# Causal masking of the decay matrix D moved from a PE mask matmul to Pool affine_select after the exponential, with the related waits, constants and setup counts

A Trainium2 kernel in raw Bass, reviewed for correctness before it was run.

## The reference

~~~python
import numpy as np
import jax
import jax.numpy as jnp
def _softmax(x, axis=-1):
    return jax.nn.softmax(x, axis=axis)
def _gelu(x):
    return jax.nn.gelu(x, approximate=True)
def _silu(x):
    return jax.nn.silu(x)
def _sigmoid(x):
    return jax.nn.sigmoid(x)
def _layernorm(x, axis=-1, eps=1e-05):
    m = jnp.mean(x, axis=axis, keepdims=True)
    v = jnp.var(x, axis=axis, keepdims=True)
    return (x - m) / jnp.sqrt(v + eps)
def _scatter_add(tgt, idx, src, axis=0):
    return tgt.at[idx].add(src)
def _segment_sum(src, seg, n):
    return jax.ops.segment_sum(src, seg, n)
kernel_name = 'mk_xattn_ffn_d1_seqx_r2_2f3fee'
def setup_inputs(seed: int=0):
    np.random.seed(seed)
    _w = jnp.asarray
    def _rec_inputs():
        import jax
        import jax.numpy as jnp
        _rk = jax.random.key(seed)
        x = -0.0005207 + 1.001 * jax.random.normal(jax.random.fold_in(_rk, 1), (8, 1024, 512), jnp.float32)
        _lenS = 1024 - jax.random.randint(jax.random.fold_in(_rk, 7), (8,), 0, max(1, 1024 // 4) + 1, jnp.int32)
        _lenS2 = 1024 - jax.random.randint(jax.random.fold_in(_rk, 8), (8,), 0, max(1, 1024 // 4) + 1, jnp.int32)
        _ctx_1024P = jax.random.normal(jax.random.fold_in(_rk, 11), (8, 16, 512), jnp.float32)
        _ctx_1024c = jax.random.dirichlet(jax.random.fold_in(_rk, 511), 0.3 * jnp.ones((16,), jnp.float32), (8, 1024))
        _ctx_1024t = jnp.einsum('bsk,bkd->bsd', _ctx_1024c, _ctx_1024P)
        _ctx_1024t = _ctx_1024t * jax.lax.rsqrt(jnp.mean(jnp.square(_ctx_1024t)) + 1e-12) * 0.953939
        ctx_1024 = -0.000514642 + 1.00011 * (_ctx_1024t + 0.3 * jax.random.normal(jax.random.fold_in(_rk, 611), (8, 1024, 512), jnp.float32))
        return (x, ctx_1024)
    x, ctx_1024 = _rec_inputs()
    def _L0_xattn_setup():
        import jax, jax.numpy as jnp
        import numpy as np
        B, S, E, NH = (1, 1024, 512, 8)
        DH = E // NH
        EPS_BACKEND = 1e-06
        EPS_NORM = 1e-05
        key = jax.random.key(seed)
        ks = jax.random.split(key, 8)
        q = jax.random.normal(ks[0], (B, S, E), jnp.float32)
        k = jax.random.normal(ks[1], (B, S, E), jnp.float32)
        v = jax.random.normal(ks[2], (B, S, E), jnp.float32)
        igate_w = jax.random.normal(ks[3], (NH, 3 * E), jnp.float32) * 0.02
        igate_b = jax.random.normal(ks[4], (NH,), jnp.float32) * 0.1
        fgate_w = jax.random.normal(ks[5], (NH, 3 * E), jnp.float32) * 0.02
        fgate_b = jnp.linspace(3.0, 6.0, NH).astype(jnp.float32)
        norm_w = 1.0 + 0.1 * jax.random.normal(ks[6], (E,), jnp.float32)
        return dict(q=q, k=k, v=v, igate_w=igate_w, igate_b=igate_b, fgate_w=fgate_w, fgate_b=fgate_b, norm_w=norm_w)
    _L0_xattn_all = _L0_xattn_setup()
    _L0_xattn_in = {k: v for k, v in _L0_xattn_all.items() if k in ('igate_w', 'igate_b', 'fgate_w', 'fgate_b', 'norm_w')}
    del _L0_xattn_all
    def _L0_ffn_setup():
        import jax, jax.numpy as jnp
        import numpy as np
        BLOCK = 16
        _GRID = jnp.array([0.0, 0.5, 1.0, 1.5, 2.0, 3.0, 4.0, 6.0], dtype=jnp.float32)
        _MID = jnp.array([0.25, 0.75, 1.25, 1.75, 2.5, 3.5, 5.0], dtype=jnp.float32)
        def fp4_quant_dequant(x):
            shape = x.shape
            xb = x.reshape(shape[:-1] + (shape[-1] // BLOCK, BLOCK))
            scale = jnp.max(jnp.abs(xb), axis=-1, keepdims=True) / 6.0
            scale = jnp.maximum(scale, jnp.float32(1e-12))
            xn = xb / scale
            idx = jnp.searchsorted(_MID, jnp.abs(xn))
            q = _GRID[idx] * jnp.sign(xn) * scale
            return q.reshape(shape)
        def fp4_linear(x, w):
            xq = fp4_quant_dequant(x)
            wq = fp4_quant_dequant(w)
            return jnp.einsum('bsk,nk->bsn', xq, wq)
        key = jax.random.key(seed)
        k1, k2, k3, k4 = jax.random.split(key, 4)
        H, I = (512, 1408)
        x = jax.random.normal(k1, (4, 2048, H), dtype=jnp.float32)
        w_gate = jax.random.normal(k2, (I, H), dtype=jnp.float32) * 0.02
        w_up = jax.random.normal(k3, (I, H), dtype=jnp.float32) * 0.02
        w_down = jax.random.normal(k4, (H, I), dtype=jnp.float32) * 0.02
        return {'x': x, 'w_gate': w_gate, 'w_up': w_up, 'w_down': w_down}
    _L0_ffn_all = _L0_ffn_setup()
    _L0_ffn_in = {k: v for k, v in _L0_ffn_all.items() if k in ('w_gate', 'w_up', 'w_down')}
    del _L0_ffn_all
    return {'x': x, 'ctx_1024': ctx_1024, 'L0_xattn_igate_w': _L0_xattn_in['igate_w'], 'L0_xattn_igate_b': _L0_xattn_in['igate_b'], 'L0_xattn_fgate_w': _L0_xattn_in['fgate_w'], 'L0_xattn_fgate_b': _L0_xattn_in['fgate_b'], 'L0_xattn_norm_w': _L0_xattn_in['norm_w'], 'L0_ffn_w_gate': _L0_ffn_in['w_gate'], 'L0_ffn_w_up': _L0_ffn_in['w_up'], 'L0_ffn_w_down': _L0_ffn_in['w_down']}
def reference(x, ctx_1024, L0_xattn_igate_w, L0_xattn_igate_b, L0_xattn_fgate_w, L0_xattn_fgate_b, L0_xattn_norm_w, L0_ffn_w_gate, L0_ffn_w_up, L0_ffn_w_down):
    import jax
    import jax.numpy as jnp
    def _L0_xattn_ref(q, k, v, igate_w, igate_b, fgate_w, fgate_b, norm_w):
        import jax, jax.numpy as jnp
        import numpy as np
        B, S, E, NH = (1, 1024, 512, 8)
        DH = E // NH
        EPS_BACKEND = 1e-06
        EPS_NORM = 1e-05
        Bq, Sq, Eq = q.shape
        nh = igate_w.shape[0]
        dh = Eq // nh
        gate_in = jnp.concatenate([q, k, v], axis=-1)
        ig = jnp.transpose(gate_in @ igate_w.T + igate_b, (0, 2, 1))
        fg = jnp.transpose(gate_in @ fgate_w.T + fgate_b, (0, 2, 1))
        qh = q.reshape(Bq, Sq, nh, dh).transpose(0, 2, 1, 3)
        kh = k.reshape(Bq, Sq, nh, dh).transpose(0, 2, 1, 3)
        vh = v.reshape(Bq, Sq, nh, dh).transpose(0, 2, 1, 3)
        log_f_cum = jnp.cumsum(jax.nn.log_sigmoid(fg), axis=-1)
        log_fg_mat = log_f_cum[:, :, :, None] - log_f_cum[:, :, None, :]
        ltr = jnp.tril(jnp.ones((Sq, Sq), dtype=bool))
        log_D = jnp.where(ltr, log_fg_mat + ig[:, :, None, :], -jnp.inf)
        max_log_D = jnp.max(log_D, axis=-1, keepdims=True)
        D = jnp.exp(log_D - max_log_D)
        qk = jnp.einsum('bhsd,bhtd->bhst', qh, kh) / jnp.sqrt(jnp.float32(dh))
        C = qk * D
        normalizer = jnp.maximum(jnp.abs(jnp.sum(C, axis=-1, keepdims=True)), jnp.exp(-max_log_D))
        h = jnp.einsum('bhst,bhtd->bhsd', C / (normalizer + EPS_BACKEND), vh)
        mean = jnp.mean(h, axis=-1, keepdims=True)
        var = jnp.var(h, axis=-1, keepdims=True)
        h_norm = (h - mean) / jnp.sqrt(var + EPS_NORM)
        h_norm = h_norm * norm_w.reshape(nh, dh)[None, :, None, :]
        return h_norm.transpose(0, 2, 1, 3).reshape(Bq, Sq, Eq)
    def _L0_ffn_ref(x, w_gate, w_up, w_down):
        import jax, jax.numpy as jnp
        import numpy as np
        BLOCK = 16
        _GRID = jnp.array([0.0, 0.5, 1.0, 1.5, 2.0, 3.0, 4.0, 6.0], dtype=jnp.float32)
        _MID = jnp.array([0.25, 0.75, 1.25, 1.75, 2.5, 3.5, 5.0], dtype=jnp.float32)
        def fp4_quant_dequant(x):
            shape = x.shape
            xb = x.reshape(shape[:-1] + (shape[-1] // BLOCK, BLOCK))
            scale = jnp.max(jnp.abs(xb), axis=-1, keepdims=True) / 6.0
            scale = jnp.maximum(scale, jnp.float32(1e-12))
            xn = xb / scale
            idx = jnp.searchsorted(_MID, jnp.abs(xn))
            q = _GRID[idx] * jnp.sign(xn) * scale
            return q.reshape(shape)
        def fp4_linear(x, w):
            xq = fp4_quant_dequant(x)
            wq = fp4_quant_dequant(w)
            return jnp.einsum('bsk,nk->bsn', xq, wq)
        gate = fp4_linear(x, w_gate)
        y = fp4_linear(x, w_up)
        h = jax.nn.silu(gate) * y
        return fp4_linear(h, w_down)
    x = x + _L0_xattn_ref(_layernorm(x, axis=-1), ctx_1024, ctx_1024, L0_xattn_igate_w, L0_xattn_igate_b, L0_xattn_fgate_w, L0_xattn_fgate_b, L0_xattn_norm_w)
    x = x + _L0_ffn_ref(_layernorm(x, axis=-1), L0_ffn_w_gate, L0_ffn_w_up, L0_ffn_w_down)
    return x
_drawn_inputs = setup_inputs
def setup_inputs(seed=0):
    import zlib
    import numpy as np
    out = dict(_drawn_inputs(seed))
    spreads = {}
    factors = {'L0_xattn_igate_b': 64.0}
    for name, (base, spread) in spreads.items():
        noise = np.random.default_rng([zlib.crc32(name.encode()), seed]).standard_normal(out[name].shape)
        drawn = base * np.exp(spread * noise) if base else spread * noise
        out[name] = jnp.asarray(drawn.astype(out[name].dtype))
    for name, factor in factors.items():
        out[name] = (out[name] * factor).astype(out[name].dtype)
    return out
~~~

## The kernel before

This version passed the check below.

Parts that the change does not touch are left out, as marked.

~~~python
from contextlib import ExitStack
import numpy as np
import concourse.bass as bass
from concourse import mybir
ALU = mybir.AluOpType
ACT = mybir.ActivationFunctionType
AX = mybir.AxisListType
F32 = mybir.dt.float32
F16 = mybir.dt.float16
BF16 = mybir.dt.bfloat16
I32 = mybir.dt.int32
P = 128
BLOCK = 16
EPS_NORM = 1e-5
EPS_BACKEND = 1e-6
TIE = 1.0 + 2.0 ** -22
MAGIC = 1.5 * 2.0 ** 22
EXPONENT = 0x7F800000
XSCALE = 2.0 ** 11
NEGINF = -1.0e30
LN_SETS = "natural_log_exp_and_others"
class Steps:
    def __init__(self):
        self.ops = {}
        self.at = {}
        self.dma = {}
        self.sems = {}
    def add(self, engine, segment, name, waits, emit):
        ops = self.ops.setdefault((engine, segment), [])
        if name is not None:
            self.at[name] = (engine, segment, sum(o[0] is not None for o in ops))
        ops.append((name, waits, emit))
    def per_tile(self, engine, segment):
        return sum(o[0] is not None for o in self.ops[engine, segment])
class Tile:
    def __init__(self, first, j=None):
        self.first, self.j = first, j
    parity = property(lambda self: self.first % 2)
    def times(self, k, plus=0):
        if self.j is None:
            return self.first * k + plus
        return self.j * (2 * k) + (self.first * k + plus)
    def halved(self, k, plus=0):
        if self.j is None:
            return self.first // 2 * k + plus
        return self.j * k + (self.first // 2 * k + plus)
    def shift(self, d):
        return Tile(self.first + d, self.j)
def mlstm_fp4_ffn(nc, x, ctx_in, ig_w, ig_b, fg_w, fg_b, norm_w, w_gate, w_up, w_down, out):
    B, S, E = x.shape
    NH = ig_w.shape[0]
    DH = E // NH
    I = w_gate.shape[0]
    NT = B * S // P
    PER_B = S // P
    EC = E // P
    IC = I // P
    HC = NH // 2
    DA = DH + 1
    XB, HB = E // BLOCK, I // BLOCK
    PIECES = [(n, min(512, I - n)) for n in range(0, I, 512)]
    NP = len(PIECES)
    assert DH == 64 and E == 512 and NT % 2 == 0 and I % P == 0
    x_rows = x.rearrange("b s e -> (b s) e")
    c_rows = ctx_in.rearrange("b s e -> (b s) e")
    o_rows = out.rearrange("b s e -> (b s) e")
    with ExitStack() as stack:
        def sb(name, shape, dt=F32):
            return stack.enter_context(nc.sbuf_tensor(name, shape, dt))
        def sem(name):
            return stack.enter_context(nc.semaphore(name))
        bank = [stack.enter_context(nc.psum_tensor(f"bank{i}", [P, 512], F32)) for i in range(8)]
        DOWN, R0, R1, R2 = 4, 5, 6, 7
        ident = sb("ident", [P, P])
        identb = sb("identb", [P, P], BF16)
        negmask = sb("negmask", [P, P], BF16)
        MQ = 64 + NH
        onehot = sb("onehot", [MQ, NH, P], BF16)
        headsel = sb("headsel", [NH, P])
        headcol = sb("headcol", [NH, HC])
        BP = 64 + 1
        ones = sb("ones", [BP, P], BF16)
        mhalf = sb("mhalf", [P, NH])
        limit = sb("limit", [NH, NT])
        nw = sb("nw", [P, E])
        NGR = 64 + NH
        gbias = sb("gbias", [1, NGR]); gb_rest = sb("gb_rest", [1, NGR]); gb_mid = sb("gb_mid", [1, NGR], BF16)
        gb = sb("gb", [BP, NGR], BF16)
        gnat = sb("gnat", [NGR, 3 * E])
        gT = sb("gT", [P, 2 * EC, NGR])
        wgT = [sb(f"wgT{s}", [P, EC, I], F16) for s in "hl"]
# ... lines 92 to 102 left out
        F = sb("F", [NH, P])
        M = sb("M", [NH, P]); M_rest = sb("M_rest", [NH, P]); M_mid = sb("M_mid", [NH, P], BF16)
        Mq = sb("Mq", [MQ, P], BF16)
        mp = sb("mp", [NH, 1]); mc = sb("mc", [NH, 1])
        rows = sb("rows", [NH, 5, P])
        dec = sb("dec", [NH, 1]); decg = sb("decg", [NH, HC])
        am = sb("am", [P, 2, NH])
        wx = sb("wx", [P, 3, NH])
        D = sb("D", [P, 2, HC, P])
        CT = sb("CT", [P, 2, HC, P])
        xw = sb("xw", [P, E])
        xwT = sb("xwT", [P, EC, P])
        vk = sb("vk", [P, NH, DA])
        Sbd = sb("Sbd", [P, HC, 2 * DA])
        St = sb("St", [P, HC, DA]); Sd = sb("Sd", [P, HC, DA])
        nr = sb("nr", [P, NH]); rn = sb("rn", [P, NH]); rr = sb("rr", [P, NH])
        vr = sb("vr", [P, NH]); ve = sb("ve", [P, NH]); rsh = sb("rsh", [P, NH]); sch = sb("sch", [P, NH])
# ... lines 120 to 138 left out
        NWB = EC * HB
# ... lines 140 to 152 left out
        add = st.add
        def dma(segment, name, waits, emit):
            st.dma[name] = segment
            st.ops.setdefault(("sp", segment), []).append((("dma", name), waits, emit))
        dma("LOAD", "x_in", [("x1_done", -2)],
            lambda e, t: e.dma_start(xb[t.parity][:, :], x_rows[bass.ds(t.times(P), P), :]))
# ... lines 159 to 163 left out
        def layernorm(seg, pre, src, dst, nm, ss, rs, nb, src_ready, dst_free):
# ... lines 165 to 172 left out
            add("pool", seg, pre + "rstd", [(pre + "var", 0)],
                lambda e, t: e.tensor_tensor(rs[:, :], ss[:, 2:3], mhalf[:, 0:1], ALU.pow))
            add("pool", seg, pre + "shift", [(pre + "rstd", 0)],
                lambda e, t: e.tensor_tensor(nb[:, :], nm[:, :], rs[:, :], ALU.mult))
            add("act", seg, pre + "done", [(pre + "shift", 0)],
                lambda e, t: e.activation(dst(t), src(t), ACT.Identity, bias=nb[:, :], scale=rs[:, :]))
        layernorm("LN1", "ln1_", lambda t: xb[t.parity][:, :], lambda t: xh[t.parity][:, :],
                  nm1, ss1, rs1, nb1, [("x_in", 0)], [("x_T", -2), ("xw_done", -2)])
        def tr_x(e, t):
            for c in range(EC):
                i = e.transpose(bank[R0][:, c * P:(c + 1) * P], xh[t.parity][:, c * P:(c + 1) * P], ident[:, :])
            return i
        add("pe", "TR", "x_T", [("ln1_done", 0), ("uc_second", -1), ("weights", None)], tr_x)
        def tr_c(e, t):
            for c in range(EC):
                i = e.transpose(bank[R1][:, c * P:(c + 1) * P], cf[t.parity][:, c * P:(c + 1) * P], ident[:, :])
            return i
        add("pe", "TR", "ctx_T", [("cf_in", 0), ("state_new", -1)], tr_c)
        add("act", "TR", "xT_sb", [("x_T", 0), ("qk_odd", -1)],
            lambda e, t: e.copy(xT[:, :, :].rearrange("p c s -> p (c s)"), bank[R0][:, :]))
        add("act", "TR", "cT_sb", [("ctx_T", 0), ("qk_odd", -1)],
            lambda e, t: e.copy(cT[:, :, :].rearrange("p c s -> p (c s)"), bank[R1][:, :]))
        gp = bank[R2]
        GR = gp[0:NGR, 0:P]
        def gates(e, t):
            e.matmul(GR, gb[:, :], ones[:, :], start=True, stop=False)
            for c in range(EC):
                e.matmul(GR, gT[:, c, :], xT[:, c, :], start=False, stop=False)
            for c in range(EC):
                i = e.matmul(GR, gT[:, EC + c, :], cT[:, c, :], start=False, stop=(c == EC - 1))
            return i
        add("pe", "GATE", "gates", [("xT_sb", 0), ("cT_sb", 0), ("uc_first", -1)], gates)
# ... lines 205 to 215 left out
        add("dve", "GATE", "M", [("a", 0), ("mp", 0)],
            lambda e, t: e.tensor_tensor_scan(M[:, :], rows[:, 0, :], rows[:, 0, :], mp[:, :], ALU.max, ALU.max))
        add("act", "GATED", "M_hi", [("M", 0), ("spread_odd", -1)], lambda e, t: e.copy(Mq[0:NH, :], M[:, :]))
        add("act", "GATED", "row2", [("M", 0)],
            lambda e, t: e.activation(rows[:, 2, :], M[:, :], ACT.Identity, bias=mp[:, :], scale=-1.0))
        add("dve", "GATEa", "mc", [("M", 0)],
            lambda e, t: e.tensor_tensor(mc[:, :], M[:, P - 1:P], F[:, P - 1:P], ALU.add))
        add("dve", "GATEa", "M_rest", [("M_hi", 0), ("M_mid2", -1)],
            lambda e, t: e.tensor_tensor(M_rest[:, :], M[:, :], Mq[0:NH, :], ALU.subtract))
        add("dve", "GATEa", "row3", [],
            lambda e, t: e.scalar_tensor_tensor(rows[:, 3, :], F[:, :], -1.0, M[:, :], ALU.mult, ALU.subtract))
        add("dve", "GATEa", "row4", [],
            lambda e, t: e.tensor_scalar(rows[:, 4, :], rows[:, 0, :], M[:, P - 1:P], None, ALU.subtract))
        add("dve", "GATEa", "M_mid", [("M_rest", 0)], lambda e, t: e.tensor_scalar(M_mid[:, :], M_rest[:, :], 1.0, None, ALU.mult))
        add("act", "GATED", "M_mid2", [("M_rest", 0), ("spread_odd", -1)], lambda e, t: e.copy(Mq[32:32 + NH, :], M_rest[:, :]))
        add("dve", "GATEb", "M_lo", [("M_mid", 0), ("spread_odd", -1)],
            lambda e, t: e.tensor_tensor(Mq[64:64 + NH, :], M_rest[:, :], M_mid[:, :], ALU.subtract))
        add("act", "GATED", "dec", [("row2", 0), ("decg", -1)],
            lambda e, t: e.activation(dec[:, :], rows[:, 2, P - 1:P], ACT.Exp))
        add("dve", "GATEb", "decg", [("dec", 0), ("dec_mm", -1)],
            lambda e, t: e.tensor_scalar(decg[:, :], headcol[:, :], dec[:, :], None, ALU.mult))
        RC = gp[:, 2 * P:2 * P + 5 * NH].rearrange("p (r h) -> p r h", r=5)
        DC = gp[:, 2 * P + 5 * NH:2 * P + 5 * NH + HC]
        def row_T(e, t):
            for r in range(5):
                i = e.transpose(RC[:, r, :], rows[:, r, :], ident[0:NH, 0:NH])
            return i
        def spread(par):
            def emit(e, t):
                b = bank[(R0, R1)[par]]
                e.matmul(b[:, :], identb[:, :], negmask[:, :].unsqueeze(1).broadcast_to([P, HC, P]), start=True, stop=False)
                for c in range(HC):
                    i = e.matmul(b[:, c * P:(c + 1) * P], onehot[:, 2 * c + par, :], Mq[:, :], start=False, stop=(c == HC - 1))
                return i
            return emit
        add("pe", "SPREAD", "spread_even", [("M_lo", 0), ("M_mid2", 0), ("f_abs", 0), ("xT_sb", 0)], spread(0))
        add("pe", "SPREAD", "spread_odd", [("cT_sb", 0)], spread(1))
        add("pe", "SPREAD", "row_T", [], row_T)
        add("pe", "SPREAD", "dec_mm", [("decg", 0)],
            lambda e, t: e.matmul(DC, headsel[:, :], decg[:, :], start=True, stop=True))
        add("act", "SPREAD", "am", [("dec_mm", 0), ("D_odd", -1), ("centred", -1)], lambda e, t: e.copy(am[:, :, :], RC[:, 0:2, :]))
        add("act", "SPREAD", "wx", [("row_T", 0), ("xw_done", -1), ("vk_done", -1), ("nr_neg", -1)],
            lambda e, t: e.activation(wx[:, :, :], RC[:, 2:5, :], ACT.Exp))
        for par in range(2):
            name = ("D_even", "D_odd")[par]
            for c in range(HC):
                add("act", "SPREAD", name if c == HC - 1 else f"{name}{c}",
                    [("am", 0), (("spread_even", "spread_odd")[par], 0), (("C_even", "C_odd")[par], -1)],
                    lambda e, t, par=par, c=c: e.activation(
                        D[:, par, c, :], bank[(R0, R1)[par]][:, c * P:(c + 1) * P], ACT.Exp, bias=am[:, 0, 2 * c + par:2 * c + par + 1]))
        add("pool", "SPREAD", "xw_done", [("wx", 0), ("ln1_done", 0), ("xw_T", -1)],
            lambda e, t: e.tensor_tensor(xw[:, :].rearrange("p (h d) -> p h d", h=NH),
                                         xh[t.parity][:, :].rearrange("p (h d) -> p h d", h=NH),
                                         per_head(wx[:, 0, :], DH), ALU.mult))
        add("pool", "SPREAD", "centred", [("am", 0), ("c_in", 0)],
            lambda e, t: e.tensor_tensor(cb[t.parity][:, :, 0:DH], cb[t.parity][:, :, 0:DH], per_head(am[:, 1, :], DH), ALU.subtract))
        add("pool", "SPREAD", "vk_done", [("wx", 0), ("centred", 0), ("state_mm", -1)],
            lambda e, t: e.tensor_tensor(vk[:, :, :], cb[t.parity][:, :, :], per_head(wx[:, 2, :], DA), ALU.mult))
        add("dve", "SPREAD", "Sd", [("wx", 0), ("state_new", -1)],
            lambda e, t: e.tensor_tensor(Sd[:, :, :], St[:, :, :], per_head(DC, DA), ALU.mult))
        def qk(par):
            def emit(e, t):
                r = slice(par * DH, (par + 1) * DH)
                for c in range(HC):
                    i = e.matmul(bank[(R2, R0)[par]][:, c * P:(c + 1) * P], cT[r, c, :], xT[r, c, :], start=True, stop=True)
                return i
            return emit
        add("pe", "QK", "qk_even", [("am", 0), ("wx", 0), ("Sd", 0)], qk(0))
        add("pe", "QK", "qk_odd", [("D_even", 0)], qk(1))
        def xw_T(e, t):
            for c in range(EC):
                i = e.transpose(bank[R1][:, c * P:(c + 1) * P], xw[:, c * P:(c + 1) * P], ident[:, :])
            return i
        add("pe", "XWT", "xw_T", [("D_odd", 0), ("xw_done", 0)], xw_T)
        for par in range(2):
            add("dve", "QK", ("C_even", "C_odd")[par],
                [(("qk_even", "qk_odd")[par], 0), (("D_even", "D_odd")[par], 0), ("u_second", -1)],
                lambda e, t, par=par: e.scalar_tensor_tensor(
                    CT[:, par, :, :].rearrange("p c s -> p (c s)"), bank[(R2, R0)[par]][:, :], DH ** -0.5,
                    D[:, par, :, :].rearrange("p c s -> p (c s)"), ALU.mult, ALU.mult))
        add("act", "XWT", "xwT_sb", [("xw_T", 0), ("u_second", -1)],
            lambda e, t: e.mul(xwT[:, :, :].rearrange("p c s -> p (c s)"), bank[R1][:, :], DH ** -0.5))
        def u_mm(half):
            def emit(e, t):
                b = bank[(R2, R0)[half]]
                for i, c in enumerate(range(half * HC // 2, (half + 1) * HC // 2)):
                    e.matmul(b[:, 2 * i * DA:2 * (i + 1) * DA], xwT[:, c, :], Sbd[:, c, :], start=True, stop=False)
                    for par in range(2):
                        o = b[:, (2 * i + par) * DA:(2 * i + par + 1) * DA]
                        last = e.matmul(o, CT[:, par, c, :], cb[t.parity][:, 2 * c + par, :], start=False, stop=(par == 1))
                return last
            return emit
        def state_mm(e, t):
            for par in range(2):
                for c in range(HC):
                    h = 2 * c + par
                    i = e.matmul(bank[R1][par * DH:(par + 1) * DH, c * DA:(c + 1) * DA],
                                 cf[t.parity][:, h * DH:(h + 1) * DH], vk[:, h, :], start=True, stop=True)
            return i
        add("pe", "U", "u_first", [("centred", 0), ("C_even", 0), ("C_odd", 0), ("xwT_sb", 0), ("Sbd_odd", -1)], u_mm(0))
        add("pe", "U", "u_second", [], u_mm(1))
        add("pe", "U", "state_mm", [("vk_done", 0), ("xwT_sb", 0)], state_mm)
        add("dve", "U", "state_new", [("state_mm", 0), ("Sd", 0), ("Sbd_odd", -1)],
            lambda e, t: e.tensor_tensor(St[:, :, :], bank[R1][:, 0:HC * DA].rearrange("p (c d) -> p c d", c=HC), Sd[:, :, :], ALU.add))
        for par in range(2):
            r = slice(par * DH, (par + 1) * DH)
            add("act", "STATE", ("Sbd_even", "Sbd_odd")[par], [("state_new", 0), ("u_second", 0)],
                lambda e, t, par=par, r=r: e.copy(Sbd[r, :, par * DA:(par + 1) * DA], St[r, :, :]))
        U = [bank[b][:, 0:NH // 2 * DA].rearrange("p (h d) -> p h d", d=DA) for b in (R2, R0)]
        for half in range(2):
            add("act", "HEAD", ("uc_first", "uc_second")[half], [(("u_first", "u_second")[half], 0), ("hn", -1), ("nr", -1)],
                lambda e, t, half=half: e.copy(uc[:, half * NH // 2:(half + 1) * NH // 2, :], U[half]))
        add("act", "HEAD", "sq", [("uc_second", 0), ("vr", -1)], lambda e, t: e.activation(sq[:, :, :], uc[:, :, 0:DH], ACT.Square))
# ... lines 329 to 337 left out
        add("dve", "HEADb", "vh_eps", [("vh", 0)], lambda e, t: e.tensor_scalar(ve[:, :], ve[:, :], EPS_NORM, None, ALU.add))
        add("pool", "HEAD", "rsh", [("vh_eps", 0), ("sch", -1)],
            lambda e, t: e.tensor_tensor(rsh[:, :], ve[:, :], mhalf[:, :], ALU.pow))
        add("dve", "HEADc", "sch", [("rsh", 0), ("rn", 0)], lambda e, t: e.tensor_tensor(sch[:, :], rn[:, :], rsh[:, :], ALU.mult))
        add("dve", "HEADc", "hn", [("sch", 0), ("uc_second", 0), ("x1_done", -1)],
            lambda e, t: e.tensor_tensor(hn[:, :, :], uc[:, :, 0:DH], per_head(sch[:, :], DH), ALU.mult))
        add("pool", "HEADw", "hw", [("hn", 0)],
            lambda e, t: e.tensor_tensor(hn[:, :, :].rearrange("p h d -> p (h d)"), hn[:, :, :].rearrange("p h d -> p (h d)"), nw[:, :], ALU.mult))
        add("pool", "HEADw", "x1_done", [("hw", 0), ("x1_kept", -2), ("x_in", 0), ("ln2_done", -2)],
            lambda e, t: e.tensor_tensor(x1[t.parity][:, :], xb[t.parity][:, :], hn[:, :, :].rearrange("p h d -> p (h d)"), ALU.add))
        layernorm("LN2", "ln2_", lambda t: x1[t.parity][:, :], lambda t: xg[:, :],
                  nm2, ss2, rs2, nb2, [("x1_done", 0)], [("xn", -1)])
        add("dve", "XQ", "xam", [("ln2_done", 0)],
            lambda e, t: e.tensor_reduce(xam[:, :], blocks(xg[:, :]), AX.X, ALU.max, apply_absolute_value=True))
        add("dve", "XQ", "xt", [("xam", 0)], lambda e, t: e.tensor_scalar(xt[:, :], xam[:, :], TIE / 6, TIE * 1e-12, ALU.mult, ALU.max))
        add("dve", "XQ", "xs", [("xq_done", -1)],
            lambda e, t: e.tensor_scalar(xs[:, :], xam[:, :], XSCALE / 6, XSCALE * 1e-12, ALU.mult, ALU.max))
        add("dve", "XQ", "xi", [("xt", 0)], lambda e, t: e.reciprocal(xi[:, :], xt[:, :]))
        add("pool", "XN", "xn", [("xi", 0), ("xq_done", -1)],
            lambda e, t: e.tensor_tensor(blocks(xn[:, :]), blocks(xg[:, :]), per_block(xi[:, :]), ALU.mult))
        add("dve", "XQb", "xp", [("xn", 0)],
# ... lines 359 to 361 left out
        add("dve", "XQb", "xr2", [("xr", 0)], lambda e, t: e.tensor_tensor(xn[:, :], xn[:, :], xp[:, :], ALU.subtract))
        add("pool", "XQ", "xq_done", [("xr2", 0), ("xs", 0), ("xq_lo", -1)],
            lambda e, t: e.tensor_tensor(blocks(xq[:, :]), blocks(xn[:, :]), per_block(xs[:, :]), ALU.mult))
        add("act", "XT", "xq_hi", [("xq_done", 0), ("xqT_in", -1)], lambda e, t: e.copy(xqs[:, 0, :], xq[:, :]))
# ... lines 366 to 374 left out
        def gu(n, chunks):
            n0, w = PIECES[n]
            def emit(e, t):
                g, y = pair(t, n)
                for c in chunks:
# ... lines 380 to 385 left out
                    e.matmul(g[:, 0:w], lo, wgT[0][:, c, n0:n0 + w], start=False, stop=last)
                    i = e.matmul(y[:, 0:w], lo, wuT[0][:, c, n0:n0 + w], start=False, stop=last)
                return i
            return emit
        for n, (n0, w) in enumerate(PIECES):
            m, d = before(n)
# ... lines 392 to 398 left out
            add("dve", f"GU{n}", f"ham{n}", [(f"h{n}", 0), ("hs", -2)],
                lambda e, t, n0=n0, w=w: e.tensor_reduce(
                    ham[t.parity][:, n0 // BLOCK:(n0 + w) // BLOCK], blocks(hb[t.parity][:, n0:n0 + w]), AX.X, ALU.max, apply_absolute_value=True))
        add("act", "KEEP", "x1_kept", [("x1_done", 0), ("out_sb", -2)],
            lambda e, t: e.copy(x1b[t.parity][:, :], x1[t.parity][:, :]))
        L = f"ham{NP - 1}"
# ... lines 405 to 410 left out
        add("dve", "HS", "hr", [("hpw", 0)], lambda e, t: e.reciprocal(hr[:, :], hpw[:, :]))
        add("dve", "HQ0", "osc", [("hpw", 0), ("out_sb", -1)],
            lambda e, t: e.tensor_scalar(osc[:, :], hpw[:, :], 2.0 ** -11, wfix[:, 2:3], ALU.mult, ALU.mult))
        add("dve", "HS", "hs2", [("hr", 0), (f"hq{NP - 1}", -1)],
            lambda e, t: e.tensor_scalar(hs2[:, :], hs[:, :], hr[:, :], 2.0 ** 11, ALU.mult, ALU.mult))
        for n, (n0, w) in enumerate(PIECES):
            s, b = slice(n0, n0 + w), slice(n0 // BLOCK, (n0 + w) // BLOCK)
            add("pool", f"HX{n}", f"hx{n}", [("hinv", 0), (f"h{n}", 0), (f"hq{n}", -1)],
                lambda e, t, s=s, b=b: e.tensor_tensor(blocks(hx[:, s]), blocks(hb[t.parity][:, s]), per_block(hi_[:, b]), ALU.mult))
            add("dve", f"HQ{n}", f"hp{n}", [(f"hx{n}", 0)],
# ... lines 421 to 423 left out
            add("dve", f"HQ{n}", f"hrb{n}", [(f"hra{n}", 0)], lambda e, t, s=s: e.tensor_tensor(hx[:, s], hx[:, s], hp[:, s], ALU.subtract))
            add("pool", f"HQ{n}", f"hq{n}", [(f"hrb{n}", 0), ("hs2", 0), (f"hq_lo{n}", -1)],
                lambda e, t, s=s, b=b: e.tensor_tensor(blocks(hq[:, s]), blocks(hx[:, s]), per_block(hs2[:, b]), ALU.mult))
            add("act", f"HT{n}", f"hq_hi{n}", [(f"hq{n}", 0), (f"hqT_in{n}", -1)],
# ... lines 428 to 432 left out
        def down(n):
            c0, nch = PIECES[n][0] // P, PIECES[n][1] // P
            def emit(e, t):
                for c in range(nch):
                    hi, lo = hqT[n][:, c, :], hqT[n][:, nch + c, :]
                    e.matmul(bank[DOWN][:, :], hi, wdT[0][:, c0 + c, :], start=(c0 + c == 0), stop=False)
                    e.matmul(bank[DOWN][:, :], hi, wdT[1][:, c0 + c, :], start=False, stop=False)
                    i = e.matmul(bank[DOWN][:, :], lo, wdT[0][:, c0 + c, :], start=False, stop=(c0 + c == IC - 1))
                return i
            return emit
        for n in range(NP):
            add("pe", f"DOWN{n}", f"down{n}", [(f"hqT_in{n}", 0)] + ([] if n else [("out_sb", -1)]), down(n))
        add("dve", "OUT", "out_sb", [(f"down{NP - 1}", 0), ("osc", 0), ("x1_kept", 0), ("out_done", -2)],
            lambda e, t: e.scalar_tensor_tensor(ob[t.parity][:, :], bank[DOWN][:, :], osc[:, :], x1b[t.parity][:, :], ALU.mult, ALU.add))
        dma("STORE", "out_done", [("out_sb", 0)],
            lambda e, t: e.dma_start(o_rows[bass.ds(t.times(P), P), :], ob[t.parity][:, :]))
        ORDER = {
            "sp": [("STORE", 4), ("HT0", 3), ("LOAD", -1), ("HT1", 3), ("HT2", 3), ("XT", 1)],
            "pe": [("TR", 0), ("GU0a", 2), ("GU0b", 2), ("GATE", 0), ("GU1a", 2), ("GU1b", 2), ("GU2a", 2), ("SPREAD", 0),
                   ("GU2b", 2), ("DOWN0", 3), ("QK", 0), ("XWT", 0), ("DOWN1", 3), ("U", 0), ("DOWN2", 3)],
            "act": [("STATE", 1), ("TR", 0), ("KEEP", 2), ("HT0", 3), ("GU0", 2), ("GATER", 0), ("LN2a", 1), ("HT1", 3), ("GATED", 0), ("LN2", 1),
                    ("LN1a", -1), ("HT2", 3), ("SPREAD", 0), ("GU1", 2), ("LN1", -1), ("XWT", 0), ("GU2", 2), ("XT", 1),
                    ("HEAD", 0)],
            "dve": [("OUT", 4), ("HQ0", 3), ("HEADc", 1), ("HQ1", 3), ("HT0", 3), ("GU0", 2), ("GATE", 0), ("GATEa", 0),
                    ("GATEb", 0), ("HT1", 3), ("HQ2", 3), ("XQ", 1), ("HT2", 3), ("SPREAD", 0), ("XQb", 1), ("GU1", 2),
                    ("QK", 0), ("GU2", 2), ("HS", 2), ("XT", 1), ("HEAD", 0), ("U", 0), ("HEADb", 0)],
            "pool": [("HQ0", 3), ("HEADw", 1), ("HQ1", 3), ("LN2", 1), ("HQ2", 3), ("XN", 1), ("SPREAD", 0), ("LN1", -1),
                     ("XQ", 1), ("HX0", 2), ("HX1", 2), ("HX2", 2), ("HEAD", 0)],
        }
        for key in st.ops:
            assert key[1] in [s for s, _ in ORDER[key[0]]], key
        for key in st.ops:
            if key[0] != "sp":
                st.sems[key] = sem("s_%s_%s" % key)
        for name in st.dma:
            st.sems[name] = [sem(f"s_{name}{i}") for i in range(2)]
        s_limits = sem("s_limits")
        s_go = sem("s_go")
        s_fill = sem("s_fill")
        s_weights = sem("s_weights")
        FIXED = {"limits": (s_limits, 1), "weights": (s_weights, 2)}
        def wait_for(e, name, tile, seen):
            if tile is None:
                s, v = FIXED[name]
                if (name,) not in seen:
                    e.wait_ge(s, v)
                    seen[(name,)] = 1
                return
            if tile.first < 0 or (tile.j is None and tile.first >= NT):
                return
            if name in st.dma:
                e.wait_ge(st.sems[name][tile.parity], tile.halved(16, 16))
                return
            engine, segment, index = st.at[name]
            key = (engine, segment)
            k = st.per_tile(engine, segment)
            v = k * tile.first + index + 1
            if seen.get(key, 0) >= v:
                return
            seen[key] = v
            e.wait_ge(st.sems[key], tile.times(k, index + 1))
        def turn(e, engine, u, j, seen):
            for segment, lag in ORDER[engine]:
                if (engine, segment) not in st.ops:
                    continue
                tile = Tile(u - lag, j)
                if j is None and not 0 <= tile.first < NT:
                    continue
                if (engine, segment) == ("act", "GATER"):
                    e.preload_act_table_set(LN_SETS)
                for name, waits, emit in st.ops[engine, segment]:
                    for dep, d in waits:
                        wait_for(e, dep, None if d is None else tile.shift(d), seen)
                    if engine == "sp" and segment[1] == "T":
                        e.sem_inc(s_go, 1)
                    i = emit(e, tile)
                    if isinstance(name, tuple):
                        i.then_inc(st.sems[name[1]][tile.parity], 16)
                    elif name is not None:
                        i.then_inc(st.sems[engine, segment], 1)
        LAST = NT + max(lag for order in ORDER.values() for _, lag in order)
        LOOP0 = 6
        LOOPS = (NT - 1 - LOOP0) // 2
        def turns(e, engine):
            for u in range(-1, LOOP0):
                turn(e, engine, u, None, {})
            with e.Fori(0, LOOPS) as j:
                seen = {}
                for half in range(2):
                    turn(e, engine, LOOP0 + half, j, seen)
            for u in range(LOOP0 + 2 * LOOPS, LAST):
                turn(e, engine, u, None, {})
        s_const = sem("s_const")
        s_in = sem("s_in")
        s_t = sem("s_t")
# ... lines 528 to 532 left out
        W_GROUPS = [lambda b: w_gate[b * P:(b + 1) * P, :], lambda b: w_up[b * P:(b + 1) * P, :],
                    lambda b: w_down[:, b * P:(b + 1) * P].rearrange("(j p) n -> p j n", p=P)]
        NG = IC
        GB = 512 // BLOCK
        DEPTH = 4
# ... lines 538 to 562 left out
        def _(e):
# ... lines 564 to 567 left out
            e.dma_start(gbias[:, 32:32 + NH], fg_b.rearrange("(a h) -> a h", a=1)).then_inc(s_in, 16)
            e.dma_start(nw[:, :], norm_w.rearrange("(a e) -> a e", a=1).broadcast_to([P, E])).then_inc(s_in, 16)
            for m in range(3):
                for b in range(NG):
# ... lines 572 to 576 left out
            for i in range(2):
                e.wait_ge(st.sems["out_done"][i], 16 * (NT // 2))
        @block.gpsimd
        def _(e):
            e.memset(gnat[:, :], 0.0).then_inc(s_const, 1)
            e.memset(gbias[:, :], 0.0).then_inc(s_const, 1)
            e.memset(gb[:, :], 0.0).then_inc(s_fill, 1)
            e.memset(ones[:, :], 1.0).then_inc(s_fill, 1)
            e.wait_ge(s_const, 2)
            e.wait_ge(s_fill, 2)
            means = gnat[64:NGR, E:2 * E].rearrange("h (k d) -> h k d", k=NH)
            e.affine_select(out=means, in_=means, compare_op=ALU.not_equal, fill=1.0 / DH, base=0,
                            pattern=[[-1, NH], [0, DH]], channel_multiplier=1).then_inc(s_fill, 1)
            e.wait_ge(s_fill, 3)
            e.memset(ident[:, :], 0.0).then_inc(s_const, 1)
            e.memset(negmask[:, :], 0.0).then_inc(s_const, 1)
            e.memset(onehot[:, :, :], 0.0).then_inc(s_const, 1)
            e.memset(Mq[:, :], 0.0).then_inc(s_const, 1)
            e.memset(headcol[:, :], 1.0).then_inc(s_const, 1)
            e.memset(headsel[:, :], 0.0).then_inc(s_const, 1)
            e.memset(limit[:, :], 3.0e38).then_inc(s_const, 1)
            e.memset(mhalf[:, :], -0.5).then_inc(s_const, 1)
            e.memset(mc[:, :], NEGINF).then_inc(s_const, 1)
            e.memset(St[:, :, :], 0.0).then_inc(s_const, 1)
            e.memset(Sbd[:, :, :], 0.0).then_inc(s_const, 1)
            for i in range(2):
                e.memset(cb[i][:, :, DH:DA], 1.0).then_inc(s_const, 1)
            e.wait_ge(s_const, 15)
            e.affine_select(out=ident[:, :], in_=ident[:, :], compare_op=ALU.not_equal, fill=1.0, base=0,
                            pattern=[[-1, P]], channel_multiplier=1).then_inc(s_const, 1)
            e.affine_select(out=negmask[:, :], in_=negmask[:, :], compare_op=ALU.is_ge, fill=NEGINF, base=0,
                            pattern=[[1, P]], channel_multiplier=-1).then_inc(s_const, 1)
            for k in range(3):
                e.wait_ge(s_const, 17 + k)
                part = onehot[32 * k:32 * k + NH, :, :]
                e.affine_select(out=part, in_=part, compare_op=ALU.not_equal, fill=-1.0, base=0,
                                pattern=[[-1, NH], [0, P]], channel_multiplier=1).then_inc(s_const, 1)
            e.affine_select(out=headcol[:, :], in_=headcol[:, :], compare_op=ALU.is_ge, fill=0.0, base=0,
                            pattern=[[-2, HC]], channel_multiplier=1).then_inc(s_const, 1)
            e.wait_ge(s_const, 21)
            e.affine_select(out=headcol[:, :], in_=headcol[:, :], compare_op=ALU.is_ge, fill=0.0, base=1,
                            pattern=[[2, HC]], channel_multiplier=-1).then_inc(s_const, 1)
            for c in range(HC):
                e.wait_ge(s_const, 22 + c)
                e.affine_select(out=headsel[:, :].rearrange("h (q d) -> h q d", q=2), in_=headsel[:, :].rearrange("h (q d) -> h q d", q=2),
                                compare_op=ALU.not_equal, fill=1.0, base=-2 * c, pattern=[[-1, 2], [0, DH]],
                                channel_multiplier=1).then_inc(s_const, 1)
            e.memset(limit[:, 0:NT:PER_B], NEGINF).then_inc(s_const, 1)
            e.wait_ge(s_const, 22 + HC + 1)
            e.tensor_copy(identb[:, :], ident[:, :]).then_inc(s_limits, 1)
            def divide(m, b):
                n = m * NG + b
                if b == 0:
                    e.wait_ge(s_sc, 8 * m + 8)
                if n >= DEPTH:
                    e.wait_ge(s_y, n - DEPTH + 1)
                e.tensor_tensor(blocks(wx_[n % DEPTH]), blocks(group(b)), per_block(wi[:, b * GB:(b + 1) * GB]), ALU.mult).then_inc(s_x, 1)
            for m in range(3):
                e.wait_ge(s_sc, 8 * m + 2)
                e.partition_all_reduce(wma[:, :], wm[:, :], P, bass.bass_isa.ReduceOp.max).then_inc(s_all, 1)
                for b in range(DEPTH):
                    divide(m, b)
                for b in range(NG):
                    n = m * NG + b
                    e.wait_ge(s_r, n + 1)
                    e.tensor_tensor(blocks(group(b)), blocks(wx_[n % DEPTH]), per_block(ws[:, b * GB:(b + 1) * GB]), ALU.mult).then_inc(s_y, 1)
                    if b + DEPTH < NG:
                        divide(m, b + DEPTH)
            turns(e, "pool")
        @block.vector
        def _(e):
# ... lines 648 to 657 left out
            def maxima(m, b):
                e.wait_ge(s_wl[b], 16 * (m + 1))
                if m > 1:
                    e.wait_ge(s_sc, 8 * (m - 2) + 8)
                e.tensor_reduce(wam[m % 2][:, b * GB:(b + 1) * GB], blocks(group(b)), AX.X, ALU.max, apply_absolute_value=True).then_inc(s_am, 1)
            def low(m, b):
                n = m * NG + b
# ... lines 665 to 730 left out
        def _(e):
            e.wait_ge(s_limits, 1)
            e.wait_ge(s_g, 1)
            for c in range(2 * EC):
                e.transpose(bank[c % 8][:, 0:NGR], gnat[:, c * P:(c + 1) * P], ident[0:NGR, 0:NGR]).then_inc(s_t2, 1)
            e.wait_ge(s_gc, 2 * EC)
            for m in range(3):
# ... lines 738 to 746 left out
_INS = ["x", "ctx_1024", "L0_xattn_igate_w", "L0_xattn_igate_b", "L0_xattn_fgate_w", "L0_xattn_fgate_b",
        "L0_xattn_norm_w", "L0_ffn_w_gate", "L0_ffn_w_up", "L0_ffn_w_down"]
def kernel(**inputs):
# ... lines 750 to 755 left out
    for name in _INS:
        a = _np.ascontiguousarray(inputs[name])
        arrays[f"in_{name}_dram"] = a
        args.append(nc.dram_tensor(f"in_{name}_dram", a.shape, _mybir.dt.from_np(a.dtype), kind="ExternalInput").ap())
    shape = arrays["in_x_dram"].shape
    args.append(nc.dram_tensor("out_dram", shape, _mybir.dt.float32, kind="ExternalOutput").ap())
# ... lines 762 to 765 left out
~~~

## The change

The additive causal mask cost one full-bank bf16 matmul per parity in `spread`, plus two constant tiles. This version drops `identb` and `negmask`, exponentiates the unmasked decay, and lets Pool zero the entries with key later than query in place. A new Pool segment `MASK` waits for each half of `D`, records that it is there, runs `affine_select`, and gates the DVE product `C_even` / `C_odd`. The setup semaphore counts are lowered to match the removed constants.

~~~diff
--- before.py
+++ after.py
@@ -71,10 +71,8 @@
             return stack.enter_context(nc.semaphore(name))
         bank = [stack.enter_context(nc.psum_tensor(f"bank{i}", [P, 512], F32)) for i in range(8)]
         DOWN, R0, R1, R2 = 4, 5, 6, 7
         ident = sb("ident", [P, P])
-        identb = sb("identb", [P, P], BF16)
-        negmask = sb("negmask", [P, P], BF16)
         MQ = 64 + NH
         onehot = sb("onehot", [MQ, NH, P], BF16)
         headsel = sb("headsel", [NH, P])
         headcol = sb("headcol", [NH, HC])
@@ -242,11 +240,10 @@
             return i
         def spread(par):
             def emit(e, t):
                 b = bank[(R0, R1)[par]]
-                e.matmul(b[:, :], identb[:, :], negmask[:, :].unsqueeze(1).broadcast_to([P, HC, P]), start=True, stop=False)
                 for c in range(HC):
-                    i = e.matmul(b[:, c * P:(c + 1) * P], onehot[:, 2 * c + par, :], Mq[:, :], start=False, stop=(c == HC - 1))
+                    i = e.matmul(b[:, c * P:(c + 1) * P], onehot[:, 2 * c + par, :], Mq[:, :], start=True, stop=True)
                 return i
             return emit
         add("pe", "SPREAD", "spread_even", [("M_lo", 0), ("M_mid2", 0), ("f_abs", 0), ("xT_sb", 0)], spread(0))
         add("pe", "SPREAD", "spread_odd", [("cT_sb", 0)], spread(1))
@@ -270,8 +267,14 @@
         add("pool", "SPREAD", "centred", [("am", 0), ("c_in", 0)],
             lambda e, t: e.tensor_tensor(cb[t.parity][:, :, 0:DH], cb[t.parity][:, :, 0:DH], per_head(am[:, 1, :], DH), ALU.subtract))
         add("pool", "SPREAD", "vk_done", [("wx", 0), ("centred", 0), ("state_mm", -1)],
             lambda e, t: e.tensor_tensor(vk[:, :, :], cb[t.parity][:, :, :], per_head(wx[:, 2, :], DA), ALU.mult))
+        for par in range(2):
+            add("pool", "MASK", f"D_done{par}", [(("D_even", "D_odd")[par], 0)], None)
+            add("pool", "MASK", ("mask_even", "mask_odd")[par], [],
+                lambda e, t, par=par: e.affine_select(
+                    out=D[:, par, :, :], in_=D[:, par, :, :], compare_op=ALU.is_ge, fill=0.0, base=0,
+                    pattern=[[0, HC], [1, P]], channel_multiplier=-1))
         add("dve", "SPREAD", "Sd", [("wx", 0), ("state_new", -1)],
             lambda e, t: e.tensor_tensor(Sd[:, :, :], St[:, :, :], per_head(DC, DA), ALU.mult))
         def qk(par):
             def emit(e, t):
@@ -288,9 +291,9 @@
             return i
         add("pe", "XWT", "xw_T", [("D_odd", 0), ("xw_done", 0)], xw_T)
         for par in range(2):
             add("dve", "QK", ("C_even", "C_odd")[par],
-                [(("qk_even", "qk_odd")[par], 0), (("D_even", "D_odd")[par], 0), ("u_second", -1)],
+                [(("qk_even", "qk_odd")[par], 0), (("mask_even", "mask_odd")[par], 0), ("u_second", -1)],
                 lambda e, t, par=par: e.scalar_tensor_tensor(
                     CT[:, par, :, :].rearrange("p c s -> p (c s)"), bank[(R2, R0)[par]][:, :], DH ** -0.5,
                     D[:, par, :, :].rearrange("p c s -> p (c s)"), ALU.mult, ALU.mult))
         add("act", "XWT", "xwT_sb", [("xw_T", 0), ("u_second", -1)],
@@ -455,9 +458,9 @@
                     ("HEAD", 0)],
             "dve": [("OUT", 4), ("HQ0", 3), ("HEADc", 1), ("HQ1", 3), ("HT0", 3), ("GU0", 2), ("GATE", 0), ("GATEa", 0),
                     ("GATEb", 0), ("HT1", 3), ("HQ2", 3), ("XQ", 1), ("HT2", 3), ("SPREAD", 0), ("XQb", 1), ("GU1", 2),
                     ("QK", 0), ("GU2", 2), ("HS", 2), ("XT", 1), ("HEAD", 0), ("U", 0), ("HEADb", 0)],
-            "pool": [("HQ0", 3), ("HEADw", 1), ("HQ1", 3), ("LN2", 1), ("HQ2", 3), ("XN", 1), ("SPREAD", 0), ("LN1", -1),
+            "pool": [("HQ0", 3), ("HEADw", 1), ("HQ1", 3), ("LN2", 1), ("HQ2", 3), ("XN", 1), ("SPREAD", 0), ("MASK", 0), ("LN1", -1),
                      ("XQ", 1), ("HX0", 2), ("HX1", 2), ("HX2", 2), ("HEAD", 0)],
         }
         for key in st.ops:
             assert key[1] in [s for s, _ in ORDER[key[0]]], key
@@ -504,8 +507,11 @@
                     for dep, d in waits:
                         wait_for(e, dep, None if d is None else tile.shift(d), seen)
                     if engine == "sp" and segment[1] == "T":
                         e.sem_inc(s_go, 1)
+                    if emit is None:
+                        e.sem_inc(st.sems[engine, segment], 1)
+                        continue
                     i = emit(e, tile)
                     if isinstance(name, tuple):
                         i.then_inc(st.sems[name[1]][tile.parity], 16)
                     elif name is not None:
@@ -588,9 +594,8 @@
             e.affine_select(out=means, in_=means, compare_op=ALU.not_equal, fill=1.0 / DH, base=0,
                             pattern=[[-1, NH], [0, DH]], channel_multiplier=1).then_inc(s_fill, 1)
             e.wait_ge(s_fill, 3)
             e.memset(ident[:, :], 0.0).then_inc(s_const, 1)
-            e.memset(negmask[:, :], 0.0).then_inc(s_const, 1)
             e.memset(onehot[:, :, :], 0.0).then_inc(s_const, 1)
             e.memset(Mq[:, :], 0.0).then_inc(s_const, 1)
             e.memset(headcol[:, :], 1.0).then_inc(s_const, 1)
             e.memset(headsel[:, :], 0.0).then_inc(s_const, 1)
@@ -600,31 +605,29 @@
             e.memset(St[:, :, :], 0.0).then_inc(s_const, 1)
             e.memset(Sbd[:, :, :], 0.0).then_inc(s_const, 1)
             for i in range(2):
                 e.memset(cb[i][:, :, DH:DA], 1.0).then_inc(s_const, 1)
-            e.wait_ge(s_const, 15)
+            e.wait_ge(s_const, 14)
             e.affine_select(out=ident[:, :], in_=ident[:, :], compare_op=ALU.not_equal, fill=1.0, base=0,
                             pattern=[[-1, P]], channel_multiplier=1).then_inc(s_const, 1)
-            e.affine_select(out=negmask[:, :], in_=negmask[:, :], compare_op=ALU.is_ge, fill=NEGINF, base=0,
-                            pattern=[[1, P]], channel_multiplier=-1).then_inc(s_const, 1)
             for k in range(3):
-                e.wait_ge(s_const, 17 + k)
+                e.wait_ge(s_const, 15 + k)
                 part = onehot[32 * k:32 * k + NH, :, :]
                 e.affine_select(out=part, in_=part, compare_op=ALU.not_equal, fill=-1.0, base=0,
                                 pattern=[[-1, NH], [0, P]], channel_multiplier=1).then_inc(s_const, 1)
             e.affine_select(out=headcol[:, :], in_=headcol[:, :], compare_op=ALU.is_ge, fill=0.0, base=0,
                             pattern=[[-2, HC]], channel_multiplier=1).then_inc(s_const, 1)
-            e.wait_ge(s_const, 21)
+            e.wait_ge(s_const, 19)
             e.affine_select(out=headcol[:, :], in_=headcol[:, :], compare_op=ALU.is_ge, fill=0.0, base=1,
                             pattern=[[2, HC]], channel_multiplier=-1).then_inc(s_const, 1)
             for c in range(HC):
-                e.wait_ge(s_const, 22 + c)
+                e.wait_ge(s_const, 20 + c)
                 e.affine_select(out=headsel[:, :].rearrange("h (q d) -> h q d", q=2), in_=headsel[:, :].rearrange("h (q d) -> h q d", q=2),
                                 compare_op=ALU.not_equal, fill=1.0, base=-2 * c, pattern=[[-1, 2], [0, DH]],
                                 channel_multiplier=1).then_inc(s_const, 1)
             e.memset(limit[:, 0:NT:PER_B], NEGINF).then_inc(s_const, 1)
-            e.wait_ge(s_const, 22 + HC + 1)
-            e.tensor_copy(identb[:, :], ident[:, :]).then_inc(s_limits, 1)
+            e.wait_ge(s_const, 20 + HC + 1)
+            e.sem_inc(s_limits, 1)
             def divide(m, b):
                 n = m * NG + b
                 if b == 0:
                     e.wait_ge(s_sc, 8 * m + 8)
~~~

## The check

The check is the build for the chip, then a run in the instruction-level simulator with its race detector on. The run must end, and the outputs must be finite and agree with the reference within bounds. The ways it can end:

A. it passes
B. a data race: two accesses to the same memory (SBUF, PSUM or DRAM) that nothing orders, a PSUM bank conflict among them
C. a semaphore race: a wait that different increments can meet, or an increment or clear that is not ordered with a wait and can change what the wait sees
D. deadlock or hang: instructions wait on each other for ever, whether the build finds the cycle, the simulator stops, or the run times out
E. NaN or inf turns up in an output or on the way
F. wrong values: finite, but they differ from the reference by more than the check allows
G. a read of memory that was never written or still holds another tile's data, or an access out of bounds
H. the build refuses the kernel: no space, an operand or instruction that the hardware rules do not allow, or a check of the builder such as low-precision accumulation
I. the chip stops the program with an error

## The review, before the run

**MASK semaphore (least trust).** `st.sems["pool","MASK"]` takes four increments per tile, in program order `D_done0`, `mask_even`, `D_done1`, `mask_odd`. `per_tile` is therefore 4. `C_even` of tile t waits for 4t+2 and `C_odd` for 4t+4. The totals agree on every trip, both in the unrolled turns and in the `Fori`.

The increments are of two kinds. The masks use `i.then_inc(...)`, which fires when `affine_select` completes. The `D_done` steps use `e.sem_inc(st.sems[engine, segment], 1)`, which the sequencer executes. The Trainium skill's PSUM page says a sequencer instruction waits only for earlier instructions to be dispatched, not completed.

`D_done1` waits only for `D_odd`, an ACT result; nothing in its wait list covers `mask_even`. After `D_done0` the count is 4t+1. If `D_odd` is already complete, `D_done1` can raise it to 4t+2 while `mask_even` is still running. The wait in `C_even` can thus be met by either increment.

The timing makes this reachable. Pool runs `xw_done`, `centred` and `vk_done` before `MASK`, each a two-input op over about 512 elements. At about 2.6 cycles per element that is roughly 3.3 us. ACT's eight 128-column exponentials take about the same time, so both halves of `D` can be ready when Pool arrives. DVE would then read `D[:, 0]` while Pool rewrites it.

`C_odd` is safer: 4t+4 needs every increment of the tile. The existing `e.sem_inc(s_go, 1)` uses a semaphore separate from the completion counts, so it is no precedent. The version is safe only if the simulator holds `sem_inc` behind earlier Pool completions.

**D reuse.** ACT rewrites `D` after `("C_even","C_odd")[par], -1`, and that product should follow the mask. The chain is sound except for the early release above. The two masks touch disjoint columns.

**PSUM.** Each `spread` matmul now has `start=True, stop=True` on its own 128 columns. A later start clears bits, not data, and no group stays open. `qk` already uses this form. The waits on `xT_sb` and `cT_sb` still protect R0 and R1. `qk_odd` waits for `D_even` and `xw_T` for `D_odd`, so both banks are read before reuse.

**Mask geometry.** Pattern `[[0, HC], [1, P]]` with `channel_multiplier=-1` keeps s − p ≥ 0 and fills 0. That is the predicate of the old `negmask`. Zero-step patterns already occur for `onehot` and `headsel`.

**Numerics.** Discarded entries are now exp(a[t] − M[s]) with t > s. The forget bias starts at 3, so a tile adds roughly 8 through F. The input gate has a spread near 0.8, and its scaled bias is constant per head and cancels. Exponents near 13 to 15 stay far below fp32 overflow at about 88. Kept entries are unchanged.

**Setup counts.** Two early memsets, ten more and two for `cb` give 14, matching `wait_ge(s_const, 14)`. The ident select gives 15, three onehot selects 18, headcol 19 and 20, headsel 24, limit 25. The last wait is 20 + 4 + 1 = 25. `e.sem_inc(s_limits, 1)` comes after that wait, so the constants are complete, and it is the only visible increment of `s_limits`.

**Deadlock.** Pool `MASK` needs only ACT `SPREAD` of the same turn. ACT reaches that segment using Pool results placed before `MASK` or from the previous turn. DVE `QK` needs `MASK`; of the Pool work after it, `XQ` needs `XQb`, which precedes `QK` on DVE, while `HX0` to `HX2` and `HEAD` need DVE's `HS` and `HEADb` from behind `QK`, but they stand behind `MASK` on Pool and do not hold it. No cycle appears.

**Space and build.** SBUF use falls and one semaphore is added. The `affine_select` operands are fp32 in SBUF, and `MASK` is listed in `ORDER`.

Chances: A 32%, B 13%, C 46%, D 2%, E 1%, F 2%, G 1%, H 2%, I 1%.
Forecast: C.

## The result

The version failed with a semaphore race.

~~~text
SemaphoreRace: DVE (I-1722) waits for semaphore $114 s_pool_MASK >= 2, which can be met by Pool (I-579) (incremented it to 1), Pool (I-580) (incremented it to 2) and also by Pool (I-579) (incremented it to 1), Pool (I-580) (incremented it to 2), Pool (I-582) (incremented it to 3), Pool (I-583) (incremented it to 4): on hardware the wait may pass after either.
~~~

## The repair

A later version passed the same check. Against the failing version:

~~~diff
--- before.py
+++ after.py
@@ -263,19 +263,19 @@
         add("pool", "SPREAD", "xw_done", [("wx", 0), ("ln1_done", 0), ("xw_T", -1)],
             lambda e, t: e.tensor_tensor(xw[:, :].rearrange("p (h d) -> p h d", h=NH),
                                          xh[t.parity][:, :].rearrange("p (h d) -> p h d", h=NH),
                                          per_head(wx[:, 0, :], DH), ALU.mult))
         add("pool", "SPREAD", "centred", [("am", 0), ("c_in", 0)],
             lambda e, t: e.tensor_tensor(cb[t.parity][:, :, 0:DH], cb[t.parity][:, :, 0:DH], per_head(am[:, 1, :], DH), ALU.subtract))
         add("pool", "SPREAD", "vk_done", [("wx", 0), ("centred", 0), ("state_mm", -1)],
             lambda e, t: e.tensor_tensor(vk[:, :, :], cb[t.parity][:, :, :], per_head(wx[:, 2, :], DA), ALU.mult))
         for par in range(2):
-            add("pool", "MASK", f"D_done{par}", [(("D_even", "D_odd")[par], 0)], None)
+            add("pool", "MASK", None, [(("D_even", "D_odd")[par], 0)], None)
             add("pool", "MASK", ("mask_even", "mask_odd")[par], [],
                 lambda e, t, par=par: e.affine_select(
                     out=D[:, par, :, :], in_=D[:, par, :, :], compare_op=ALU.is_ge, fill=0.0, base=0,
                     pattern=[[0, HC], [1, P]], channel_multiplier=-1))
         add("dve", "SPREAD", "Sd", [("wx", 0), ("state_new", -1)],
             lambda e, t: e.tensor_tensor(Sd[:, :, :], St[:, :, :], per_head(DC, DA), ALU.mult))
         def qk(par):
             def emit(e, t):
                 r = slice(par * DH, (par + 1) * DH)
@@ -503,19 +503,19 @@
                     continue
                 if (engine, segment) == ("act", "GATER"):
                     e.preload_act_table_set(LN_SETS)
                 for name, waits, emit in st.ops[engine, segment]:
                     for dep, d in waits:
                         wait_for(e, dep, None if d is None else tile.shift(d), seen)
                     if engine == "sp" and segment[1] == "T":
                         e.sem_inc(s_go, 1)
                     if emit is None:
-                        e.sem_inc(st.sems[engine, segment], 1)
+                        e.sem_inc(s_go, 1)
                         continue
                     i = emit(e, tile)
                     if isinstance(name, tuple):
                         i.then_inc(st.sems[name[1]][tile.parity], 16)
                     elif name is not None:
                         i.then_inc(st.sems[engine, segment], 1)
         LAST = NT + max(lag for order in ORDER.values() for _, lag in order)
         LOOP0 = 6
         LOOPS = (NT - 1 - LOOP0) // 2
~~~

## Which parts matter

Each of these was run through the same check:

- only the part of the repair at lines 272 to 272 (from `add("pool", "MASK", f"D_done{par}", [(("D_even", "D_odd")[par], 0)], N`) of the failing version: failed with a data race ("RaceCondition: Single-core race (core 0) / READ(D) without proper synchronization with prior op WRITE(D) which is Pool instruction #114, but this READ is only synchronized with Pool instructions through #112. / Prior Instruction I-580 :  PL TensorScalarAffineSelect out=[dt.float32@D_set:[[1024, 128], [1, 512]]] in=[R[Pool_zero], dt.float32@D_set:[[1024, 128], [1, 512]]] base=0 pattern=[[0, 4], [1, 128]] channel_multiplier=-1 compare_op=AluOpType.is_ge fill_value=nan  update:S[s_pool_MASK]++1")
- only the part of the repair at lines 512 to 512 (from `e.sem_inc(st.sems[engine, segment], 1)`) of the failing version: deadlocked ("DeadlockException: Deadlock detected! / simulate(): machine quiescent with 15 timeline(s) still parked — deadlock: /   core 0 I-120: parked on SemWait { wait: SyncWait { sync_type: semaphore, id: 128, ant_name: Some("s_pool_HEADw"), wait_mode: sem_ge_imm, wait_value: Some(2), wait_reg: None }, receive_overhead_ns: 0 }")

## Why

The fault is in how the `MASK` segment counts. For each `par` the segment adds a named step `D_done{par}` whose `emit` is `None`, then the named `affine_select`. `Steps.add` numbers named steps in order: `D_done0` is 0, `mask_even` 1, `D_done1` 2, `mask_odd` 3. `per_tile` is 4. For tile 0, `wait_for` makes `C_even` wait for 4·0 + 1 + 1 = 2, which is the `s_pool_MASK >= 2` of the message.

The four increments go onto one semaphore but are of two kinds. The masks use `i.then_inc(st.sems[engine, segment], 1)`, tied to the instruction's completion. The `D_done` steps use `e.sem_inc(st.sems[engine, segment], 1)`, a step of its own on Pool. `D_done1` waits only for `D_odd`, an ACT result. Nothing makes it wait for `mask_even` to complete.

After `D_done0` the count is 1. If `D_odd` is ready, `D_done1` can bring it to 2 while `mask_even` still runs. The value 2 therefore has two possible sources, and `C_even` may read `D[:, 0]` before it is masked.

By their order, I-579 is `D_done0`, I-580 `mask_even`, I-582 `D_done1` and I-583 `mask_odd`. The first partial run names I-580 as the affine select, which fits if the numbering is the same in both runs.

The repair has two halves and needs both. Naming the step `None` takes it out of the count, so `per_tile` becomes 2, `C_even` waits for 2t+1 and `C_odd` for 2t+2. Sending the bare increment to `s_go` keeps it off `s_pool_MASK`. Then only the completions of the two selects, both on Pool and in order, raise that semaphore. This cures the fault: `C_even`'s value can be reached only through `mask_even`.

Each half alone fails in the way the counts predict:

- With only the name changed, `C_even` of tile 0 waits for 1, but the bare increment before `mask_even` still raises the semaphore to 1. DVE reads `D` with no order against the select, which is the reported data race: synchronized through Pool #112, while the write is #114.
- With only the target changed, the code still counts four per tile while two arrive. In turn 0, DVE stands in `QK` at `C_odd`, waiting for 4, and tile 0 supplies 2. More could come only from Pool's `MASK` of tile 1. That needs ACT's `D_even` and `am` of tile 1, hence `dec_mm` and `decg`. `decg` is in DVE's `GATEb` of turn 1, which stands behind `QK` of turn 0, so DVE waits for work behind itself. The parked wait for `s_pool_HEADw` at 2 is for `x1_done` of tile 0. That step needs `hn`, in DVE's `HEADc` of turn 1, so it follows from the same stall.

The `start=True, stop=True` matmuls in `spread`, the removed constants, the new setup counts, `e.sem_inc(s_limits, 1)`, the select's pattern and the place in `ORDER` have nothing to do with the fault. The repair leaves them all as they are and the check passes.

Three things are not settled. The message's second list runs through I-583, and the checker's exact rule for such lists is not shown. Which engine I-120 belongs to is not shown. Nor does any run show whether the bare increment is needed at all; dropping it entirely was not run.

## On a chip

It could do harm on a chip: the Trainium skill's PSUM page says a semaphore operation on the sequencer waits only for earlier instructions to be dispatched, so `D_done1` could release `C_even` while `mask_even` still runs, and unmasked future entries would enter `CT`. It needs `D_odd` to be finished by then, and no chip run is shown, so how often it would strike is open.

## The review in hindsight

The review was right. The deciding step was to count the semaphore's increments by kind and not only by number: "The increments are of two kinds". It then asked what orders the third one and found that "nothing in its wait list covers `mask_even`". From that it gave the sequence 4t+1, then 4t+2 by `D_done1`; the wait it named is, for tile 0, the `s_pool_MASK >= 2` that the tool reported, though the message itself lists I-582 as raising the count to 3.

It also set `e.sem_inc(s_go, 1)` apart as no precedent, because `s_go` is separate from the completion counts. The repair moves the bare increment to exactly that semaphore. Its finding that the totals agree was true and was rightly not taken as proof of safety. The areas it closed (PSUM groups, setup counts, mask geometry, deadlock) stayed unchanged in the version that passed. No real flaw is seen.

## What to carry to other kernels

When a step is added to a segment whose semaphore counts completions, check what kind of increment it makes: without a wait for that completion or an explicit drain ahead of it, a bare semaphore increment on the engine is not ordered behind the completion of that engine's earlier instruction. A correct total is not enough; for each awaited value, ask which subsets of the increments can reach it. When such a step is taken off a counted semaphore, change both the increment and the count behind the waits, for here one without the other gave a data race or a deadlock.
